# A change to a kernel

A Trainium2 kernel in raw Bass. Each change is traced through the code before it is run; then its result is given, and at the end why.

## The reference

~~~python
import numpy as np
import jax
import jax.numpy as jnp
def _softmax(x, axis=-1):
    return jax.nn.softmax(x, axis=axis)
def _gelu(x):
    return jax.nn.gelu(x, approximate=True)
def _silu(x):
    return jax.nn.silu(x)
def _sigmoid(x):
    return jax.nn.sigmoid(x)
def _layernorm(x, axis=-1, eps=1e-05):
    m = jnp.mean(x, axis=axis, keepdims=True)
    v = jnp.var(x, axis=axis, keepdims=True)
    return (x - m) / jnp.sqrt(v + eps)
def _scatter_add(tgt, idx, src, axis=0):
    return tgt.at[idx].add(src)
def _segment_sum(src, seg, n):
    return jax.ops.segment_sum(src, seg, n)
kernel_name = 'mk_gnn_resnorm_d1_gnn_r8_602edb'
def setup_inputs(seed: int=0):
    np.random.seed(seed)
    _w = jnp.asarray
    def _rec_inputs():
        import jax
        import jax.numpy as jnp
        _gk = jax.random.key(seed)
        x = -0.0003713 + 1 * jax.random.normal(jax.random.fold_in(_gk, 1), (6250, 128), jnp.float32)
        _s = jax.random.randint(jax.random.fold_in(_gk, 2), (50000,), 0, 6250, jnp.int32)
        _d = jax.random.randint(jax.random.fold_in(_gk, 3), (50000,), 0, 6250, jnp.int32)
        _loop = jnp.arange(6250, dtype=jnp.int32)
        src = jnp.concatenate([_s, _d, _loop])
        dst = jnp.concatenate([_d, _s, _loop])
        _o = jnp.argsort(dst, stable=True)
        src = src[_o]
        dst = dst[_o]
        edge_attr_64 = 0.000102155 + 1.00015 * jax.random.normal(jax.random.fold_in(_gk, 11), (106250, 64), jnp.float32)
        edge_weight = jax.random.uniform(jax.random.fold_in(_gk, 13), (106250,), jnp.float32, 0.0, 0.999999)
        return (x, src, dst, edge_attr_64, edge_weight)
    x, src, dst, edge_attr_64, edge_weight = _rec_inputs()
    def _L0_gnn_setup():
        import jax, jax.numpy as jnp
        import numpy as np
        N_NODES = 12500
        N_EDGES = 62500
        IN_CH = 128
        EDGE_CH = 64
        def _glorot(key, shape):
            fan_in, fan_out = (shape[0], shape[1])
            lim = (6.0 / (fan_in + fan_out)) ** 0.5
            return jax.random.uniform(key, shape, jnp.float32, -lim, lim)
        key = jax.random.key(seed)
        ks = jax.random.split(key, 14)
        x = jax.random.normal(ks[0], (N_NODES, IN_CH), jnp.float32)
        edge_index = jax.random.randint(ks[1], (2, N_EDGES), 0, N_NODES, jnp.int64)
        edge_attr = jax.random.normal(ks[2], (N_EDGES, EDGE_CH), jnp.float32)
        timestamps = jax.random.uniform(ks[3], (N_EDGES,), jnp.float32)
        We1 = _glorot(ks[4], (EDGE_CH, 2 * EDGE_CH))
        be1 = jnp.zeros((2 * EDGE_CH,), jnp.float32)
        We2 = _glorot(ks[5], (2 * EDGE_CH, IN_CH))
        be2 = jnp.zeros((IN_CH,), jnp.float32)
        Wt = _glorot(ks[6], (1, IN_CH))
        bt = jnp.zeros((IN_CH,), jnp.float32)
        Wn1 = _glorot(ks[7], (2 * IN_CH, IN_CH))
        bn1 = jnp.zeros((IN_CH,), jnp.float32)
        Wn2 = _glorot(ks[8], (IN_CH, IN_CH))
        bn2 = jnp.zeros((IN_CH,), jnp.float32)
        return {'x': x, 'edge_index': edge_index, 'edge_attr': edge_attr, 'timestamps': timestamps, 'We1': We1, 'be1': be1, 'We2': We2, 'be2': be2, 'Wt': Wt, 'bt': bt, 'Wn1': Wn1, 'bn1': bn1, 'Wn2': Wn2, 'bn2': bn2}
    _L0_gnn_all = _L0_gnn_setup()
    _L0_gnn_in = {k: v for k, v in _L0_gnn_all.items() if k in ('We1', 'be1', 'We2', 'be2', 'Wt', 'bt', 'Wn1', 'bn1', 'Wn2', 'bn2')}
    del _L0_gnn_all
    return {'x': x, 'src': src, 'dst': dst, 'edge_attr_64': edge_attr_64, 'edge_weight': edge_weight, 'L0_gnn_We1': _L0_gnn_in['We1'], 'L0_gnn_be1': _L0_gnn_in['be1'], 'L0_gnn_We2': _L0_gnn_in['We2'], 'L0_gnn_be2': _L0_gnn_in['be2'], 'L0_gnn_Wt': _L0_gnn_in['Wt'], 'L0_gnn_bt': _L0_gnn_in['bt'], 'L0_gnn_Wn1': _L0_gnn_in['Wn1'], 'L0_gnn_bn1': _L0_gnn_in['bn1'], 'L0_gnn_Wn2': _L0_gnn_in['Wn2'], 'L0_gnn_bn2': _L0_gnn_in['bn2']}
def reference(x, src, dst, edge_attr_64, edge_weight, L0_gnn_We1, L0_gnn_be1, L0_gnn_We2, L0_gnn_be2, L0_gnn_Wt, L0_gnn_bt, L0_gnn_Wn1, L0_gnn_bn1, L0_gnn_Wn2, L0_gnn_bn2):
    import jax
    import jax.numpy as jnp
    def _L0_gnn_ref(x, edge_index, edge_attr, timestamps, We1, be1, We2, be2, Wt, bt, Wn1, bn1, Wn2, bn2):
        import jax, jax.numpy as jnp
        import numpy as np
        N_NODES = 12500
        N_EDGES = 62500
        IN_CH = 128
        EDGE_CH = 64
        def _glorot(key, shape):
            fan_in, fan_out = (shape[0], shape[1])
            lim = (6.0 / (fan_in + fan_out)) ** 0.5
            return jax.random.uniform(key, shape, jnp.float32, -lim, lim)
        ts = timestamps[:, None]
        ef = jax.nn.relu(edge_attr @ We1 + be1) @ We2 + be2
        tw = jax.nn.sigmoid(ts @ Wt + bt)
        ef = ef * tw
        row, col = (edge_index[0], edge_index[1])
        combined = jnp.concatenate([x[row], ef], axis=1)
        msg = jax.nn.relu(combined @ Wn1 + bn1) @ Wn2 + bn2
        out = jax.ops.segment_sum(msg, col, num_segments=x.shape[0])
        return out + x
    edge_index = jnp.stack([src, dst])
    x = _layernorm(x + _L0_gnn_ref(x, edge_index, edge_attr_64, edge_weight, L0_gnn_We1, L0_gnn_be1, L0_gnn_We2, L0_gnn_be2, L0_gnn_Wt, L0_gnn_bt, L0_gnn_Wn1, L0_gnn_bn1, L0_gnn_Wn2, L0_gnn_bn2), axis=-1)
    return x
_drawn_inputs = setup_inputs
def setup_inputs(seed=0):
    import zlib
    import numpy as np
    out = dict(_drawn_inputs(seed))
    spreads = {'L0_gnn_be1': (0.0, 0.1),
     'L0_gnn_be2': (0.0, 0.1),
     'L0_gnn_bt': (0.0, 0.678),
     'L0_gnn_bn1': (0.0, 0.1),
     'L0_gnn_bn2': (0.0, 0.1)}
    factors = {'edge_weight': 8.0, 'L0_gnn_Wt': 7.903}
    for name, (base, spread) in spreads.items():
        noise = np.random.default_rng([zlib.crc32(name.encode()), seed]).standard_normal(out[name].shape)
        drawn = base * np.exp(spread * noise) if base else spread * noise
        out[name] = jnp.asarray(drawn.astype(out[name].dtype))
    for name, factor in factors.items():
        out[name] = (out[name] * factor).astype(out[name].dtype)
    return out
~~~

## The kernel

This version passes the check below. Parts that the changes do not touch are left out, as marked.

~~~python
from contextlib import ExitStack
import concourse.bass as bass
from concourse import mybir
ALU = mybir.AluOpType
ACT = mybir.ActivationFunctionType
AX_X = mybir.AxisListType.X
F32 = mybir.dt.float32
BF16 = mybir.dt.bfloat16
I32 = mybir.dt.int32
DVE_ENGINE = mybir.EngineType.DVE
PE_ENGINE = mybir.EngineType.PE
# ... lines 12 to 18 stand in the diff
EPS = 1e-5
NT = 125
BT = 4
XCH = 10
PARTS = 3
ORDER = [0, 2, 1, 3]
def gnn_kernel(nc, x, src, dst, edge_attr, edge_weight, We1, be1, We2, be2, Wt, bt, Wn1, bn1, Wn2, bn2, out):
    N, C = x.shape
    E, F = edge_attr.shape
    SUPERS = 1 + E // SE
    G = SUPERS * SG
# ... lines 30 to 36 stand in the diff
    CHUNKS = NTILES // XCH
    ZERO = -(-(N + W) // len(BLOCKS))
    assert C == P and F == 64 and E % SE and SUPERS % 2 == 0 and P < G <= 2 * P
    assert N % NT == 0 and NTILES % XCH == 0 and 0 < SHARED <= GE
    table = nc.dram_tensor("node_table", (N, C), F32).ap()
    t_parts = nc.dram_tensor("t_parts", (PARTS, G, GE), BF16).ap()
    spans_dram = nc.dram_tensor("spans_dram", (G, 2), I32).ap()
    with ExitStack() as ctx:
# ... lines 45 to 48 left out
        def sem(name):
            return ctx.enter_context(nc.semaphore(name))
        ident = sb("ident", [P, P])
        ones_parts = sb("ones_parts", [PARTS, P], BF16)
        node_ids = sb("node_ids", [P, N + W])
        we1 = sb("we1", [P, C])
        we2 = sb("we2", [P, C])
        wn1 = sb("wn1", [P, 2, C])
        wn2 = sb("wn2", [P, C])
        be1_c, be2_c, wt_c, bt_c = (sb(n, [P, 1]) for n in ("be1_c", "be2_c", "wt_c", "bt_c"))
        bn1_all = sb("bn1_all", [P, C])
        bn2_all = sb("bn2_all", [P, C])
        x_sb = sb("x_sb", [NT, NTILES, C])
        table_sb = sb("table_sb", [NT, 3, BT, C])
        sums = sb("sums", [P, N + W])
        counts = sb("counts", [P, N + W])
        zero_c = sb("zero_c", [P, 1])
        stats = sb("stats", [NT, NTILES, 6])
        mean_var = sb("mean_var", [NT, NTILES, 2])
        std, rstd, shift = (sb(n, [NT, NTILES]) for n in ("std", "rstd", "shift"))
        eps_c = sb("eps_c", [P, 1])
        src_rows = sb("src_rows", [P, 2, GE], I32)
        dst_rows = sb("dst_rows", [P, 2, GE], I32)
        t_split = sb("t_split", [P, 2, PARTS, GE], BF16)
        span_f = sb("span_f", [P, 2, 2])
        span_i = sb("span_i", [P, 2, 2], I32)
        src_e = sb("src_e", [P, G + BODY, TILES])
        dst_e = sb("dst_e", [P, G, TILES])
        spans = sb("spans", [1, G, 2], I32)
        widths = sb("widths", [1, G])
        widest = sb("widest", [1, SUPERS], I32)
        ea = [sb(f"ea{i}", [P, SG, TILES * F]) for i in range(2)]
        tp = [sb(f"tp{i}", [PARTS, SG, GE], BF16) for i in range(2)]
# ... lines 82 to 94 left out
        ids_f = h[:, 0:4, :].rearrange("p (a b) e -> p a b e", a=2)
        t_left = h[:, 4:6, :]
        t_rows = h[:, 6:8, :]
        xT = efw[:, :, :].rearrange("p b (t n) -> p b t n", t=BT)
        psT = psum("psT", [P, 2, P])
        psH = psum("psH", [P, 2, 512])
        psB = psum("psB", [P, GE])
        psE = psum("psE", [P, GE])
# ... lines 103 to 110 stand in the diff
        edges_in = [sem(f"edges_in{i}") for i in range(2)]
        gather_in = [sem(f"gather_in{i}") for i in range(BODY)]
        y_out = sem("y_out")
        ident_ready, ones_ready, node_ids_ready, tables_zero = (
            sem(n) for n in ("ident_ready", "ones_ready", "node_ids_ready", "tables_zero"))
        xg_ps, xgT_ready = sem("xg_ps"), sem("xgT_ready")
        xT_ps, xT_ready, table_ps, table_ready = (sem(n) for n in ("xT_ps", "xT_ready", "table_ps", "table_ready"))
        src_cast, dst_cast, dst_masked = sem("src_cast"), sem("dst_cast"), sem("dst_masked")
        ids_ps, src_e_ready, dst_e_ready = sem("ids_ps"), sem("src_e_ready"), sem("dst_e_ready")
        split_step, span_found, span_ready, spans_ready = (
            sem(n) for n in ("split_step", "span_found", "span_ready", "spans_ready"))
        idx_ready = sem("idx_ready")
        eaT_ps, eaT_ready, h1_ps, h1_ready = (sem(n) for n in ("eaT_ps", "eaT_ready", "h1_ps", "h1_ready"))
        t_ps, tw_ready, ef_ps, efw_ready = (sem(n) for n in ("t_ps", "tw_ready", "ef_ps", "efw_ready"))
        msg_ps, pre_ready, h_ready = (sem(n) for n in ("msg_ps", "pre_ready", "h_ready"))
        onehot_ready, hits_ready, counts_added = (sem(n) for n in ("onehot_ready", "hits_ready", "counts_added"))
        sum_ps, sums_added = sem("sum_ps"), sem("sums_added")
        more_onehot, more_hits, more_counted, more_sum, more_added = (
            sem(n) for n in ("more_onehot", "more_hits", "more_counted", "more_sum", "more_added"))
        y_ps, y_ready, stats_ready, moments_ready = (sem(n) for n in ("y_ps", "y_ready", "stats_ready", "moments_ready"))
        std_ready, rstd_ready, shift_ready, y_done = (sem(n) for n in ("std_ready", "rstd_ready", "shift_ready", "y_done"))
        block = ctx.enter_context(nc.Block())
        x_tiles = x.rearrange("(t n) c -> n t c", n=NT)
        out_tiles = out.rearrange("(t n) c -> n t c", n=NT)
        table_tiles = table.rearrange("(t n) c -> n t c", n=NT)
        def wait(eng, semaphore, value):
            if not (isinstance(value, int) and value <= 0):
                eng.wait_ge(semaphore, value)
        def live(i, k, lag):
            return not isinstance(i, int) or (k >= lag if i == 0 else k < lag)
# ... lines 141 to 147 stand in the diff
                    step(i, k)
            for k in range(depth):
                step(TURNS, k)
        def span_of(engine, g):
            return (nc.values_load(spans[0:1, bass.ds(g, 1), 0], engines=(engine,), min_val=0, max_val=N - 1),
                    nc.values_load(spans[0:1, bass.ds(g, 1), 1], engines=(engine,), min_val=0, max_val=N - 1))
        def least_of(engine, g):
            return nc.values_load(spans[0:1, bass.ds(g, 1), 0], engines=(engine,), min_val=0, max_val=N - 1)
        def by_group(a):
# ... lines 157 to 198 stand in the diff
            for c in range(CHUNKS):
                sp.wait_ge(y_done, (c + 1) * XCH)
                sp.dma_start(out_tiles[:, c * XCH:(c + 1) * XCH, :],
                             x_sb[:, c * XCH:(c + 1) * XCH, :]).then_inc(y_out, 16)
            sp.wait_ge(y_out, 16 * CHUNKS)
        @block.gpsimd
        def _(pool):
            pool.memset(ident[:, :], 0.0).then_inc(ident_ready, 1)
# ... lines 207 to 209 left out
            pool.iota(node_ids[:, 0:P], pattern=[[1, P]], base=0, channel_multiplier=0,
                      allow_small_or_imprecise_dtypes=True).then_inc(node_ids_ready, 1)
            pool.memset(ones_parts[:, :], 1.0).then_inc(ones_ready, 1)
            pool.memset(eps_c[:, :], EPS).then_inc(ones_ready, 1)
            pool.memset(zero_c[:, :], 0.0).then_inc(ones_ready, 1)
            pool.memset(sums[:, :], 0.0).then_inc(tables_zero, 1)
            def gather_group(slot, q, rows):
                place = slot * SG + q
                for n in range(q * TILES, (q + 1) * TILES):
                    t = n - q * TILES
                    pool.indirect_dma_start(
                        gathered[:, place, t * C:(t + 1) * C], None, rows,
                        bass.IndirectOffsetOnAxis(idx[slot][:, n:n + 1], 0)).then_inc(gather_in[place], 16)
            for place in range(BODY):
                slot, q = place // SG, place % SG
                if q == 0:
                    pool.wait_ge(idx_ready, slot + 1)
                if place == RAW:
                    for r in range(3):
                        pool.wait_ge(table_out[r], 16 * len(BLOCKS[r::3]))
                gather_group(slot, q, x if place < RAW else table)
            with pool.Fori(1, TURNS) as i:
                for slot in range(2):
                    m = i * 2 + slot
                    pool.wait_ge(idx_ready, m + 1)
                    pool.nop(nofuse=True)
                    for q in range(SG):
                        pool.wait_ge(pre_ready, (m - 2) * SG + (q + 1))
                        pool.nop(nofuse=True)
# ... lines 239 to 275 stand in the diff
                    act.wait_ge(eaT_ps, g + 1)
                    wait(act, h1_ps, g - 1)
                    nc.scalar.activation(eaT[:, k % 2, :, :], psT[:, :, :], ACT.Copy).then_inc(eaT_ready, 1)
                if live(i, k, 1):
                    g = i * BODY + (k - 1)
                    act.wait_ge(h1_ps, g + 1)
                    wait(act, ef_ps, g - 1)
                    nc.scalar.activation(h1[:, (k - 1) % 2, :, :], psH[:, :, 0:GE // 2], ACT.Relu,
                                         bias=be1_c[:, :]).then_inc(h1_ready, 1)
                    act.wait_ge(t_ps, g + 1)
                    wait(act, efw_ready, g - 1)
                    nc.scalar.activation(tw[:, (k - 1) % 2, :], psB[:, :], ACT.Sigmoid, bias=bt_c[:, :],
                                         scale=wt_c[:, :]).then_inc(tw_ready, 1)
                if raw(i, k - 2):
                    act.wait_ge(xg_ps, k - 1)
                    wait(act, msg_ps, k - 2)
                    nc.scalar.activation(xgT[:, :], psX[:, :], ACT.Copy).then_inc(xgT_ready, 1)
                if live(i, k, 3):
                    g = i * BODY + (k - 3)
                    act.wait_ge(pre_ready, g + 1)
# ... lines 296 to 301 stand in the diff
            def normalize(b):
                t0, n = BLOCKS[b]
                act.wait_ge(shift_ready, b + 1)
                for t in range(t0, t0 + n):
                    nc.scalar.activation(x_sb[:, t, :], x_sb[:, t, :], ACT.Identity, bias=shift[:, t:t + 1],
                                         scale=rstd[:, t:t + 1]).then_inc(y_done, 1)
            act.wait_ge(ones_ready, 2)
            for b, (t0, n) in enumerate(BLOCKS):
                act.wait_ge(moments_ready, (t0 + n))
                nc.scalar.activation(std[:, t0:t0 + n], mean_var[:, t0:t0 + n, 1], ACT.Sqrt,
                                     bias=eps_c[0:NT, :]).then_inc(std_ready, 1)
                if b >= 1:
                    normalize(b - 1)
# ... lines 315 to 330 stand in the diff
                    pe.wait_ge(x_in[c], 16)
# ... lines 332 to 338 stand in the diff
                pe.wait_ge(xT_ready, b + 1)
# ... lines 340 to 358 stand in the diff
                wide = nc.values_load(widest[0:1, bass.ds(m, 1)], engines=(PE_ENGINE,), min_val=0, max_val=N - 1)
                with pe.If(wide >= W):
                    wait(pe, sums_added, g)
                    for q in range(SG):
                        lo, hi = span_of(PE_ENGINE, m * SG + q)
                        with pe.If(hi - lo >= W):
                            with pe.Fori(lo + W, hi + 1, W):
# ... lines 366 to 368 left out
                                for t in range(TILES):
                                    mm = nc.tensor.matmul(psA[:, 0:W], h[:, place + q, t * C:(t + 1) * C],
                                                          onehot_more[:, t, :], start=(t == 0), stop=(t == TILES - 1))
                                mm.then_inc(more_sum, 1)
                                pe.wait_ge(more_added, n)
            def step(i, k):
                if live(i, k, 0) and not (isinstance(i, int) and i == TURNS):
                    g = i * BODY + k
                    if k % SG == 0:
                        pe.wait_ge(edges_in[k // SG], i * 32 + 32)
                    wait(pe, eaT_ready, g)
                    for a in range(2):
                        mm = nc.tensor.transpose(psT[:, a, :], ea[k // SG][:, k % SG, a * P:(a + 1) * P], ident[:, :])
                    mm.then_inc(eaT_ps, 1)
                if live(i, k, 1):
# ... lines 384 to 386 left out
                    for a in range(2):
                        mm = nc.tensor.matmul(psH[:, a, 0:GE // 2], we1[a * F:(a + 1) * F, :],
                                              eaT[a * F:(a + 1) * F, (k - 1) % 2, :, :], start=True, stop=True)
                    mm.then_inc(h1_ps, 1)
                    wait(pe, tw_ready, g)
                    nc.tensor.matmul(psB[:, :], ones_parts[:, :], tp[(k - 1) // SG % 2][:, (k - 1) % SG, :],
                                     start=True, stop=True).then_inc(t_ps, 1)
# ... lines 394 to 399 left out
                if raw(i, k - 2):
                    place = k - 2
                    pe.wait_ge(gather_in[place], 16 * TILES)
                    wait(pe, xgT_ready, place)
                    for t in range(TILES):
                        mm = nc.tensor.transpose(psX[:, t * P:(t + 1) * P], gathered[:, place, t * C:(t + 1) * C],
                                                 ident[:, :])
                    mm.then_inc(xg_ps, 1)
                if live(i, k, 3):
# ... lines 409 to 413 left out
                    for t in range(TILES):
                        at = slice(t * P, (t + 1) * P)
                        mm = nc.tensor.matmul(psM[:, at], efw[:, (k - 3) % 2, at], wn1[:, 1, :],
                                              start=True, stop=not raw(i, k - 3))
                        if raw(i, k - 3):
                            mm = nc.tensor.matmul(psM[:, at], xgT[:, at], wn1[:, 0, :], start=False, stop=True)
                    mm.then_inc(msg_ps, 1)
                if live(i, k, 4):
                    g = i * BODY + (k - 4)
                    pe.wait_ge(h_ready, g + 1)
                    if k % SG == SG - 1:
                        more_windows(i * 2 + (k - 4) // SG, g, (k - 4) // SG % 2 * SG)
                    pe.wait_ge(onehot_ready, g + 1)
                    wait(pe, sums_added, g)
                    for t in range(TILES):
# ... lines 429 to 438 stand in the diff
            for b, (t0, n) in enumerate(BLOCKS):
                if b >= 2:
# ... lines 441 to 480 stand in the diff
                left = t_left[0:R, b, :]
                if s >= 2:
                    dve.wait_ge(split_step, s - 1)
                if part == 0:
                    ins = nc.vector.tensor_copy(
                        left.rearrange("g (o i p) -> g o i p", o=2, i=2),
                        t_rows[0:R, b, :].rearrange("g (p i o) -> g o i p", i=2, o=2))
                elif part % 2:
                    ins = nc.vector.tensor_copy(t_split[0:R, b, part // 2, :], left)
# ... lines 490 to 525 stand in the diff
            dve.reg_mov(windows, 0)
            def find_hits(to, lo, g):
                return nc.vector.tensor_tensor(
                    to, node_ids[:, bass.ds(lo, W)].rearrange("p (a w) -> p a w", a=1).to_broadcast([P, TILES, W]),
                    dst_e[:, bass.ds(g, 1), :].rearrange("p a t -> p (a t)").rearrange("p (t a) -> p t a", a=1)
                    .to_broadcast([P, TILES, W]), ALU.is_equal)
            def add_tiles(to, hot):
# ... lines 533 to 536 left out
            def more_windows(m, g, counted):
                wide = nc.values_load(widest[0:1, bass.ds(m, 1)], engines=(DVE_ENGINE,), min_val=0, max_val=N - 1)
                with dve.If(wide >= W):
                    wait(dve, sums_added, g)
                    wait(dve, counts_added, counted)
                    for q in range(SG):
                        lo, hi = span_of(DVE_ENGINE, m * SG + q)
                        with dve.If(hi - lo >= W):
                            with dve.Fori(lo + W, hi + 1, W) as at:
                                dve.reg_add(windows, windows, 1)
                                n = dve.snap(windows, min_val=1)
                                find_hits(onehot_more[:, :, :], at, m * SG + q).then_inc(more_onehot, 1)
# ... lines 549 to 553 left out
                                add_at(sums, at, psA[:, 0:W]).then_inc(more_added, 1)
# ... lines 555 to 557 left out
            def step(i, k):
                if live(i, k, 3):
                    g = i * BODY + (k - 3)
                    least[(k - 3) % BODY] = lo = least_of(DVE_ENGINE, g)
                    wait(dve, sum_ps, g - 1)
                    find_hits(onehot[:, (k - 3) % 2, :, :], lo, g).then_inc(onehot_ready, 1)
                if live(i, k, 2):
                    g = i * BODY + (k - 2)
                    dve.wait_ge(ef_ps, g + 1)
                    dve.wait_ge(tw_ready, g + 1)
                    wait(dve, msg_ps, g - 1)
                    nc.vector.scalar_tensor_tensor(efw[:, (k - 2) % 2, :], psE[:, :], be2_c[:, :], tw[:, (k - 2) % 2, :],
                                                   ALU.add, ALU.mult).then_inc(efw_ready, 1)
                if live(i, k, 3):
                    g = i * BODY + (k - 3)
                    dve.wait_ge(onehot_ready, g + 1)
                    add_tiles(hits[:, (k - 3) % 2, :], onehot[:, (k - 3) % 2, :, :]).then_inc(hits_ready, 1)
                    dve.wait_ge(msg_ps, g + 1)
                    place = (k - 3) % BODY
                    dve.wait_ge(gather_in[place], (i if k < 3 else i + 1) * (16 * TILES))
                    wait(dve, h_ready, g - 1)
                    tiled = "p (t c) -> p t c"
                    if raw(i, k - 3):
                        rest = bn1_all[:, :].rearrange("p (a c) -> p a c", a=1).to_broadcast([P, TILES, C])
                    else:
                        rest = gathered[:, place, :].rearrange(tiled, c=C)
                    nc.vector.tensor_tensor(pre[:, (k - 3) % 2, :].rearrange(tiled, c=C),
                                            psM[:, :].rearrange(tiled, c=C), rest, ALU.add).then_inc(pre_ready, 1)
                    if place % SG == SG - 1 and not (isinstance(i, int) and i == TURNS):
                        stage_indices(i * 2 + (k - 3) // SG + 2, place // SG)
                    dve.wait_ge(hits_ready, g + 1)
                    wait(dve, counts_added, g)
                    add_at(counts, lo, hits[:, (k - 3) % 2, :]).then_inc(counts_added, 1)
                if live(i, k, 4):
                    g = i * BODY + (k - 4)
                    if k % SG == SG - 1:
                        last = isinstance(i, int) and i == TURNS
                        more_windows(i * 2 + (k - 4) // SG, g, G if last else g + 2)
                    lo = least_of(DVE_ENGINE, g) if k == 0 or (k - 4) % BODY not in least else least[(k - 4) % BODY]
                    dve.wait_ge(sum_ps, g + 1)
                    wait(dve, sums_added, g)
                    add_at(sums, lo, psA[:, 0:W]).then_inc(sums_added, 1)
            main_loop(dve, step, 4)
            def rescale(b):
                t0, n = BLOCKS[b]
                at = slice(t0, t0 + n)
                dve.wait_ge(std_ready, b + 1)
                nc.vector.reciprocal(rstd[:, at], std[:, at]).then_inc(rstd_ready, 1)
                dve.wait_ge(rstd_ready, b + 1)
                nc.vector.scalar_tensor_tensor(shift[:, at], mean_var[:, at, 0], -1.0, rstd[:, at], ALU.mult, ALU.mult)\
                    .then_inc(shift_ready, 1)
            for b, (t0, n) in enumerate(BLOCKS):
# ... lines 610 to 616 stand in the diff
                    nc.vector.bn_stats(stats[:, t, :], x_sb[:, t, :]).then_inc(stats_ready, 1)
                for t in range(t0, t0 + n):
                    dve.wait_ge(stats_ready, t + 1)
                    nc.vector.bn_aggr(mean_var[:, t, :], stats[:, t, :]).then_inc(moments_ready, 1)
                if b >= 1:
                    rescale(b - 1)
            rescale(len(BLOCKS) - 1)
# ... lines 624 to 642 left out
~~~

## The check

Each version is built for the chip and then run in the instruction-level simulator with its race detector on. The run must end, and the outputs must be finite and agree with the reference within bounds. A version can fail by a data race, a semaphore race, a deadlock, NaN or inf, wrong values, a read of memory that it has not written, or a refusal by the build. The simulator fills memory that was never written with NaN and refuses most reads of bytes that still belong to an earlier tile.

## Change 1, to the kernel above

~~~diff
--- before.py
+++ after.py
@@ -12,7 +12,6 @@
 P = 128
 TILES = 4
 GE = TILES * P
-N_WEIGHTS = 11
 SG = 4
 SE = SG * GE
 W = 64
@@ -30,7 +29,8 @@
     SHARED = SUPERS * SE - E
     BODY = 2 * SG
     TURNS = SUPERS // 2
-    RAW = BODY - 3
+    RAW = BODY - 2
+    EARLY = 2
     ROWS = [P, G - P]
     NTILES = N // NT
     BLOCKS = [(t, min(BT, NTILES - t)) for t in range(0, NTILES, BT)]
@@ -103,8 +103,9 @@
         psM = psum("psM", [P, GE])
         psA = psum("psA", [P, 512])
         psX = psum("psX", [P, 512])
-        banks = [psE, psM]
-        weights_in, src_in, dst_in, t_in = (sem(n) for n in ("weights_in", "src_in", "dst_in", "t_in"))
+        xT_banks, table_banks = [psX, psE], [psM, psA]
+        y_banks = [psE, psM]
+        wn1_in, weights_in, src_in, dst_in, t_in = (sem(n) for n in ("wn1_in", "weights_in", "src_in", "dst_in", "t_in"))
         x_in = [sem(f"x_in{i}") for i in range(CHUNKS)]
         table_out = [sem(f"table_out{i}") for i in range(3)]
         t_out, span_out, spans_in = sem("t_out"), sem("span_out"), sem("spans_in")
@@ -141,7 +142,7 @@
         def raw(i, g):
             return isinstance(i, int) and i == 0 and 0 <= g < RAW
         def main_loop(eng, step, depth):
-            for k in range(BODY):
+            for k in range(EARLY, BODY):
                 step(0, k)
             with eng.Fori(1, TURNS) as i:
                 for k in range(BODY):
@@ -157,42 +158,70 @@
             return [a[E - SE:E].rearrange("(g e) -> g e", e=GE),
                     a[0:(P - SG) * GE].rearrange("(g e) -> g e", e=GE),
                     a[(P - SG) * GE:(G - SG) * GE].rearrange("(g e) -> g e", e=GE)]
+        col, row = "(c a) -> c a", "(a c) -> a c"
+        loads_first = [(wn1[:, :, :], Wn1.rearrange("(a k) c -> k a c", k=P)),
+                       (bn1_all[:, :], bn1.rearrange(row, a=1).to_broadcast([P, C]))]
+        loads_act = [(we1[0:F, :], We1), (we1[F:2 * F, :], We1), (be1_c[:, :], be1.rearrange(col, a=1)),
+                     (we2[:, :], We2)]
+        loads_sp = [(bt_c[:, :], bt.rearrange(col, a=1)), (wt_c[:, :], Wt.rearrange("a c -> c a")),
+                    (be2_c[:, :], be2.rearrange(col, a=1)), (wn2[:, :], Wn2),
+                    (bn2_all[:, :], bn2.rearrange(row, a=1).to_broadcast([P, C]))]
+        N_WEIGHTS = len(loads_act) + len(loads_sp)
         @block.sync
         def _(sp):
-            def load_rows(tile, a, landed):
-                last, first, second = by_group(a)
-                sp.dma_start(tile[0:SG, 0, :], last).then_inc(landed, 16)
-                sp.dma_start(tile[SG:P, 0, :], first).then_inc(landed, 16)
-                sp.dma_start(tile[0:ROWS[1], 1, :], second).then_inc(landed, 16)
-            load_rows(src_rows, src, src_in)
-            for c in range(CHUNKS):
+            def load_x(c):
                 sp.dma_start(x_sb[:, c * XCH:(c + 1) * XCH, :],
                              x_tiles[:, c * XCH:(c + 1) * XCH, :]).then_inc(x_in[c], 16)
-                if c == 0:
-                    load_rows(dst_rows, dst, dst_in)
-                if c == 1:
-                    load_rows(t_rows, edge_weight, t_in)
-            sp.wait_ge(span_ready, 2)
-            for b in range(2):
-                sp.dma_start(spans_dram[b * P:b * P + ROWS[b], :], span_i[0:ROWS[b], b, :]).then_inc(span_out, 16)
-            sp.wait_ge(span_out, 32)
-            sp.dma_start(spans[:, :, :], spans_dram.rearrange("(a g) k -> a g k", a=1)).then_inc(spans_in, 16)
-            sp.wait_ge(split_step, 12)
-            for b in range(2):
-                sp.dma_start(t_parts[:, b * P:b * P + ROWS[b], :].rearrange("k g e -> g k e"),
-                             t_split[0:ROWS[b], b, :, :]).then_inc(t_out, 16)
-            def load_super(m, slot, start):
-                if not isinstance(m, int):
-                    sp.wait_ge(eaT_ps, (m - 1) * SG)
-                    sp.wait_ge(t_ps, (m - 1) * SG)
+            def load_rows(tile, a, landed, parts=(0, 1, 2)):
+                last, first, second = by_group(a)
+                places = [(tile[0:SG, 0, :], last), (tile[SG:P, 0, :], first), (tile[0:ROWS[1], 1, :], second)]
+                for n in parts:
+                    sp.dma_start(*places[n]).then_inc(landed, 16)
+            load_rows(src_rows, src, src_in, (0, 1))
+            load_x(0)
+            load_rows(src_rows, src, src_in, (2,))
+            load_rows(dst_rows, dst, dst_in)
+            load_x(1)
+            load_x(2)
+            load_rows(t_rows, edge_weight, t_in)
+            for c in range(3, CHUNKS):
+                load_x(c)
+            for to, of in loads_sp:
+                sp.dma_start(to, of).then_inc(weights_in, 16)
+            def load_edges(slot, start):
                 sp.dma_start(ea[slot][:, :, :],
                              edge_attr[bass.ds(start, SE), :].rearrange("(g p j) f -> p g (j f)", p=P, j=TILES))\
                     .then_inc(edges_in[slot], 16)
-                if isinstance(m, int) and m == 0:
+            def load_t(m, slot):
+                sp.dma_start(tp[slot][:, :, :], t_parts[:, bass.ds(m * SG, SG), :]).then_inc(edges_in[slot], 16)
+            for b, (t0, n) in enumerate(BLOCKS):
+                sp.wait_ge(table_ready, b + 1)
+                sp.dma_start(table_tiles[:, t0:t0 + n, :], table_sb[:, b % 3, 0:n, :])\
+                    .then_inc(table_out[b % 3], 16)
+                if b == 1:
+                    sp.wait_ge(span_ready, 2)
+                    for r in range(2):
+                        sp.dma_start(spans_dram[r * P:r * P + ROWS[r], :], span_i[0:ROWS[r], r, :])\
+                            .then_inc(span_out, 16)
+                if b == 4:
+                    sp.wait_ge(span_out, 32)
+                    sp.dma_start(spans[:, :, :], spans_dram.rearrange("(a g) k -> a g k", a=1)).then_inc(spans_in, 16)
+                    load_edges(0, E - SE)
+                if b == 5:
+                    sp.wait_ge(split_step, 12)
+                    for r in range(2):
+                        sp.dma_start(t_parts[:, r * P:r * P + ROWS[r], :].rearrange("k g e -> g k e"),
+                                     t_split[0:ROWS[r], r, :, :]).then_inc(t_out, 16)
+                if b == 8:
                     sp.wait_ge(t_out, 32)
-                sp.dma_start(tp[slot][:, :, :], t_parts[:, bass.ds(m * SG, SG), :]).then_inc(edges_in[slot], 16)
-            load_super(0, 0, E - SE)
-            load_super(1, 1, 0)
+                    load_t(0, 0)
+            load_edges(1, 0)
+            load_t(1, 1)
+            def load_super(m, slot, start):
+                sp.wait_ge(eaT_ps, (m - 1) * SG)
+                sp.wait_ge(t_ps, (m - 1) * SG)
+                load_edges(slot, start)
+                load_t(m, slot)
             with sp.Fori(1, TURNS) as i:
                 load_super(i * 2, 0, i * (2 * SE) - SE)
                 load_super(i * 2 + 1, 1, i * (2 * SE))
@@ -239,37 +268,16 @@
                         gather_group(slot, q, table)
         @block.scalar
         def _(act):
-            col, row = "(c a) -> c a", "(a c) -> a c"
-            loads = [(wn1[:, :, :], Wn1.rearrange("(a k) c -> k a c", k=P)),
-                     (bn1_all[:, :], bn1.rearrange(row, a=1).to_broadcast([P, C])),
-                     (we1[0:F, :], We1), (we1[F:2 * F, :], We1), (we2[:, :], We2),
-                     (be1_c[:, :], be1.rearrange(col, a=1)), (be2_c[:, :], be2.rearrange(col, a=1)),
-                     (bt_c[:, :], bt.rearrange(col, a=1)), (wt_c[:, :], Wt.rearrange("a c -> c a")),
-                     (wn2[:, :], Wn2), (bn2_all[:, :], bn2.rearrange(row, a=1).to_broadcast([P, C]))]
-            assert len(loads) == N_WEIGHTS
-            for to, of in loads:
+            for to, of in loads_first:
+                act.dma_start(to, of).then_inc(wn1_in, 16)
+            for to, of in loads_act:
                 act.dma_start(to, of).then_inc(weights_in, 16)
-            def store_table(b):
-                t0, n = BLOCKS[b]
-                act.wait_ge(table_ready, b + 1)
-                act.dma_start(table_tiles[:, t0:t0 + n, :], table_sb[:, b % 3, 0:n, :])\
-                    .then_inc(table_out[b % 3], 16)
-            for b, (t0, n) in enumerate(BLOCKS):
-                act.wait_ge(xT_ps, b + 1)
-                if b >= 2:
-                    act.wait_ge(table_ps, b - 1)
-                nc.scalar.activation(xT[:, b % 2, 0:n, 0:NT],
-                                     psH[:, b % 2, :].rearrange("p (t n) -> p t n", t=BT)[:, 0:n, 0:NT],
-                                     ACT.Copy).then_inc(xT_ready, 1)
+            act.wait_ge(ones_ready, 3)
+            nc.scalar.activation(std[:, 0:1], zero_c[0:NT, :], ACT.Sigmoid)
+            def zero_counts(b):
                 at = slice(b * ZERO, min(N + W, (b + 1) * ZERO))
-                if b == 0:
-                    act.wait_ge(ones_ready, 3)
                 nc.scalar.activation(counts[:, at], zero_c[:, :].to_broadcast([P, at.stop - at.start]), ACT.Copy)\
                     .then_inc(tables_zero, 1)
-                if b >= 1:
-                    store_table(b - 1)
-            store_table(len(BLOCKS) - 1)
-            act.wait_ge(weights_in, 16 * N_WEIGHTS)
             def step(i, k):
                 if live(i, k, 0) and not (isinstance(i, int) and i == TURNS):
                     g = i * BODY + k
@@ -296,6 +304,18 @@
                     if (k - 3) % SG == 0:
                         wait(act, sum_ps, g - SG)
                     nc.scalar.activation(h[:, (k - 3) % BODY, :], pre[:, (k - 3) % 2, :], ACT.Relu).then_inc(h_ready, 1)
+            for b, (t0, n) in enumerate(BLOCKS):
+                act.wait_ge(xT_ps, b + 1)
+                if b >= 2:
+                    act.wait_ge(table_ps, b - 1)
+                nc.scalar.activation(xT[:, b % 2, 0:n, 0:NT],
+                                     xT_banks[b % 2][:, :].rearrange("p (t n) -> p t n", t=BT)[:, 0:n, 0:NT],
+                                     ACT.Copy).then_inc(xT_ready, 1)
+                zero_counts(b)
+                if b == len(BLOCKS) - 3:
+                    act.wait_ge(weights_in, 16 * N_WEIGHTS)
+                if b >= len(BLOCKS) - EARLY:
+                    step(0, b - (len(BLOCKS) - EARLY))
             act.wait_ge(split_step, 12)
             act.wait_ge(ids_ps, 4)
             main_loop(act, step, 3)
@@ -315,16 +335,16 @@
             normalize(len(BLOCKS) - 1)
         @block.tensor
         def _(pe):
-            def transpose_ids(a, b, bank):
+            def transpose_ids(a, b):
                 rows = ids_f[0:ROWS[b], a, b, :].rearrange("g (p j) -> g j p", j=TILES)
                 for q, j in enumerate(ORDER):
-                    mm = nc.tensor.transpose(bank[:, q * P:q * P + ROWS[b]], rows[:, j, :],
+                    mm = nc.tensor.transpose(psH[:, b, q * P:q * P + ROWS[b]], rows[:, j, :],
                                              ident[0:ROWS[b], 0:ROWS[b]])
                 mm.then_inc(ids_ps, 1)
             pe.wait_ge(ident_ready, 2)
-            pe.wait_ge(src_cast, 2)
-            transpose_ids(0, 0, psX)
-            transpose_ids(0, 1, psA)
+            for b in range(2):
+                pe.wait_ge(src_cast, b + 1)
+                transpose_ids(0, b)
             def transpose_x(b):
                 t0, n = BLOCKS[b]
                 for c in range(t0 // XCH, (t0 + n - 1) // XCH + 1):
@@ -332,7 +352,8 @@
                 if b >= 2:
                     pe.wait_ge(xT_ready, b - 1)
                 for q in range(n):
-                    mm = nc.tensor.transpose(psH[:, b % 2, q * P:q * P + NT], x_sb[:, t0 + q, :], ident[0:NT, 0:NT])
+                    mm = nc.tensor.transpose(xT_banks[b % 2][:, q * P:q * P + NT], x_sb[:, t0 + q, :],
+                                             ident[0:NT, 0:NT])
                 mm.then_inc(xT_ps, 1)
             def multiply_x(b):
                 t0, n = BLOCKS[b]
@@ -340,19 +361,9 @@
                 if b >= 2:
                     pe.wait_ge(table_ready, b - 1)
                 for q in range(n):
-                    mm = nc.tensor.matmul(banks[b % 2][0:NT, q * P:(q + 1) * P], xT[:, b % 2, q, 0:NT], wn1[:, 0, :],
+                    mm = nc.tensor.matmul(table_banks[b % 2][0:NT, q * P:(q + 1) * P], xT[:, b % 2, q, 0:NT], wn1[:, 0, :],
                                           start=True, stop=True)
                 mm.then_inc(table_ps, 1)
-            transpose_x(0)
-            pe.wait_ge(weights_in, 16 * N_WEIGHTS)
-            for b in range(len(BLOCKS)):
-                if b + 1 < len(BLOCKS):
-                    transpose_x(b + 1)
-                multiply_x(b)
-            pe.wait_ge(dst_masked, 1)
-            for b, bank in enumerate((psX, psA)):
-                pe.wait_ge(src_e_ready, b + 1)
-                transpose_ids(1, b, bank)
             windows = pe.alloc_register("pe_windows")
             pe.reg_mov(windows, 0)
             def more_windows(m, g, place):
@@ -429,10 +440,26 @@
                         mm = nc.tensor.matmul(psA[:, 0:W], h[:, (k - 4) % BODY, t * C:(t + 1) * C],
                                               onehot[:, (k - 4) % 2, t, :], start=(t == 0), stop=(t == TILES - 1))
                     mm.then_inc(sum_ps, 1)
-            pe.wait_ge(dst_e_ready, 2)
+            transpose_x(0)
+            pe.wait_ge(wn1_in, 32)
+            for b in range(len(BLOCKS)):
+                if b + 1 < len(BLOCKS):
+                    transpose_x(b + 1)
+                multiply_x(b)
+                if b == 3:
+                    pe.wait_ge(dst_masked, 1)
+                    for r in range(2):
+                        pe.wait_ge(src_e_ready, r + 1)
+                        transpose_ids(1, r)
+                if b == len(BLOCKS) - EARLY - 1:
+                    pe.wait_ge(weights_in, 16 * N_WEIGHTS)
+                    pe.wait_ge(dst_e_ready, 2)
+                    pe.wait_ge(ones_ready, 1)
+                if 0 <= b - (len(BLOCKS) - EARLY - 1) < EARLY:
+                    step(0, b - (len(BLOCKS) - EARLY - 1))
+            pe.wait_ge(xT_ready, len(BLOCKS))
             pe.wait_ge(table_ready, len(BLOCKS))
             pe.wait_ge(spans_ready, 2)
-            pe.wait_ge(ones_ready, 1)
             main_loop(pe, step, 4)
             pe.wait_ge(sums_added, G)
             pe.wait_ge(counts_added, G)
@@ -441,40 +468,40 @@
                     pe.wait_ge(y_ready, b - 1)
                 for q in range(n):
                     at = slice((t0 + q) * NT, (t0 + q + 1) * NT)
-                    rows = banks[b % 2][0:NT, q * P:(q + 1) * P]
+                    rows = y_banks[b % 2][0:NT, q * P:(q + 1) * P]
                     nc.tensor.matmul(rows, sums[:, at], wn2[:, :], start=True, stop=False)
                     mm = nc.tensor.matmul(rows, counts[:, at], bn2_all[:, :], start=False, stop=True)
                 mm.then_inc(y_ps, 1)
         @block.vector
         def _(dve):
-            for a, rows, landed, cast in ((0, src_rows, src_in, src_cast), (1, dst_rows, dst_in, dst_cast)):
-                dve.wait_ge(landed, 48)
-                for b in range(2):
-                    nc.vector.tensor_copy(ids_f[0:ROWS[b], a, b, :], rows[0:ROWS[b], b, :]).then_inc(cast, 1)
-            nc.vector.memset(src_e[:, G:G + BODY, :], 0.0)
-            def spread(ids, b, bank, ready):
+            def cast(a, rows, b, done):
+                nc.vector.tensor_copy(ids_f[0:ROWS[b], a, b, :], rows[0:ROWS[b], b, :]).then_inc(done, 1)
+            def spread(ids, b, ready):
                 nc.vector.tensor_copy(ids[:, b * P:b * P + ROWS[b], :].rearrange("p g q -> p q g"),
-                                      bank[:, :].rearrange("p (q g) -> p q g", q=TILES)[:, :, 0:ROWS[b]])\
+                                      psH[:, b, :].rearrange("p (q g) -> p q g", q=TILES)[:, :, 0:ROWS[b]])\
                     .then_inc(ready, 1)
             def stage_indices(m, slot):
                 nc.vector.tensor_copy(idx[slot][:, :], src_e[:, bass.ds(m * SG, SG), :].rearrange("p g q -> p (g q)"))\
                     .then_inc(idx_ready, 1)
-            for b, bank in enumerate((psX, psA)):
-                dve.wait_ge(ids_ps, b + 1)
-                spread(src_e, b, bank, src_e_ready)
-            dve.wait_ge(src_e_ready, 2)
+            nc.vector.memset(src_e[:, G:G + BODY, :], 0.0)
+            dve.wait_ge(src_in, 48)
+            for b in range(2):
+                cast(0, src_rows, b, src_cast)
+            dve.wait_ge(ids_ps, 1)
+            spread(src_e, 0, src_e_ready)
+            dve.wait_ge(src_e_ready, 1)
             stage_indices(0, 0)
             stage_indices(1, 1)
+            dve.wait_ge(ids_ps, 2)
+            spread(src_e, 1, src_e_ready)
+            dve.wait_ge(dst_in, 48)
+            for b in range(2):
+                cast(1, dst_rows, b, dst_cast)
             dve.wait_ge(dst_cast, 2)
-            for b in range(2):
+            def find_spans(b):
                 for n, op in enumerate((ALU.min, ALU.max)):
                     nc.vector.tensor_reduce(span_f[0:ROWS[b], b, n:n + 1], ids_f[0:ROWS[b], 1, b, :], AX_X, op)\
                         .then_inc(span_found, 1)
-            dve.wait_ge(span_found, 4)
-            for b in range(2):
-                nc.vector.tensor_copy(span_i[0:ROWS[b], b, :], span_f[0:ROWS[b], b, :]).then_inc(span_ready, 1)
-            nc.vector.memset(ids_f[0:1, 1, 0, 0:SHARED], -1.0).then_inc(dst_masked, 1)
-            dve.wait_ge(t_in, 48)
             def split_t(s):
                 b, part = s % 2, s // 2
                 R = ROWS[b]
@@ -490,36 +517,51 @@
                 else:
                     ins = nc.vector.tensor_tensor(left, left, t_split[0:R, b, part // 2 - 1, :], ALU.subtract)
                 ins.then_inc(split_step, 1)
-            dve.wait_ge(weights_in, 16 * N_WEIGHTS)
+            def double_ids(n):
+                have = P << n
+                more = min(have, N + W - have)
+                if more > 0:
+                    dve.wait_ge(node_ids_ready, 1 + n)
+                    nc.vector.tensor_scalar(node_ids[:, have:have + more], node_ids[:, 0:more], float(have), None,
+                                            ALU.add).then_inc(node_ids_ready, 1)
+            dve.wait_ge(wn1_in, 32)
             for b, (t0, n) in enumerate(BLOCKS):
-                if b < 12:
-                    split_t(b)
                 dve.wait_ge(table_ps, b + 1)
                 if b >= 3:
                     dve.wait_ge(table_out[b % 3], b // 3 * 16)
                 nc.vector.tensor_tensor(table_sb[:, b % 3, 0:n, :],
-                                        banks[b % 2][0:NT, 0:n * C].rearrange("p (t c) -> p t c", c=C),
+                                        table_banks[b % 2][0:NT, 0:n * C].rearrange("p (t c) -> p t c", c=C),
                                         bn1_all[0:NT, :].rearrange("p (a c) -> p a c", a=1).to_broadcast([NT, n, C]),
                                         ALU.add).then_inc(table_ready, 1)
-            doublings = 0
-            for b, bank in enumerate((psX, psA)):
-                dve.wait_ge(ids_ps, b + 3)
-                spread(dst_e, b, bank, dst_e_ready)
-            dve.wait_ge(spans_in, 16)
-            nc.vector.tensor_tensor(widths[:, :], spans[:, :, 1], spans[:, :, 0], ALU.subtract).then_inc(spans_ready, 1)
-            dve.wait_ge(spans_ready, 1)
-            nc.vector.tensor_reduce(widest[:, :], widths[:, :].rearrange("a (m g) -> a m g", g=SG), AX_X, ALU.max)\
-                .then_inc(spans_ready, 1)
+                if b == 0:
+                    find_spans(0)
+                if b == 1:
+                    find_spans(1)
+                    dve.wait_ge(span_found, 4)
+                    for r in range(2):
+                        nc.vector.tensor_copy(span_i[0:ROWS[r], r, :], span_f[0:ROWS[r], r, :]).then_inc(span_ready, 1)
+                    nc.vector.memset(ids_f[0:1, 1, 0, 0:SHARED], -1.0).then_inc(dst_masked, 1)
+                    dve.wait_ge(t_in, 48)
+                if 2 <= b < 6:
+                    for s in range((b - 2) * 3, (b - 1) * 3):
+                        split_t(s)
+                if b == 6:
+                    for r in range(2):
+                        dve.wait_ge(ids_ps, 3 + r)
+                        spread(dst_e, r, dst_e_ready)
+                if b == 7:
+                    dve.wait_ge(spans_in, 16)
+                    nc.vector.tensor_tensor(widths[:, :], spans[:, :, 1], spans[:, :, 0], ALU.subtract)\
+                        .then_inc(spans_ready, 1)
+                    dve.wait_ge(spans_ready, 1)
+                    nc.vector.tensor_reduce(widest[:, :], widths[:, :].rearrange("a (m g) -> a m g", g=SG), AX_X,
+                                            ALU.max).then_inc(spans_ready, 1)
+                if b >= 6:
+                    double_ids(b - 6)
+            doublings = next(n for n in range(16) if P << n >= N + W)
+            dve.wait_ge(node_ids_ready, 1 + doublings)
             dve.wait_ge(dst_e_ready, 2)
-            have = P
-            dve.wait_ge(node_ids_ready, 1)
-            while have < N + W:
-                more = min(have, N + W - have)
-                nc.vector.tensor_scalar(node_ids[:, have:have + more], node_ids[:, 0:more], float(have), None, ALU.add)\
-                    .then_inc(node_ids_ready, 1)
-                have += more
-                doublings += 1
-                dve.wait_ge(node_ids_ready, 1 + doublings)
+            dve.wait_ge(weights_in, 16 * N_WEIGHTS)
             dve.wait_ge(tables_zero, 1 + len(BLOCKS))
             dve.wait_ge(spans_ready, 2)
             windows = dve.alloc_register("dve_windows")
@@ -610,7 +652,7 @@
                 rows = x_sb[:, t0:t0 + n, :]
                 dve.wait_ge(y_ps, b + 1)
                 nc.vector.scalar_tensor_tensor(rows, rows, 2.0,
-                                               banks[b % 2][0:NT, 0:n * C].rearrange("p (t c) -> p t c", c=C),
+                                               y_banks[b % 2][0:NT, 0:n * C].rearrange("p (t c) -> p t c", c=C),
                                                ALU.mult, ALU.add).then_inc(y_ready, 1)
                 dve.wait_ge(y_ready, b + 1)
                 for t in range(t0, t0 + n):
~~~

### Trace

1. The diff, in order.
   - Constants: `N_WEIGHTS` moves; `RAW` goes from `BODY - 3` to `BODY - 2`; `EARLY = 2` is new.
   - PSUM: `xT_banks` are psX and psE, `table_banks` are psM and psA, `y_banks` are psE and psM; ids use psH. New semaphore `wn1_in`.
   - `main_loop` starts its prologue at `EARLY`.
   - SP: loads reordered, part of the weights taken over, plus table stores, span and t round trips, and first edge loads.
   - ACT: first weight loads, a dummy Sigmoid into std, `zero_counts`, xT copies, two early steps.
   - PE: ids into psH, second ids at b == 3, early steps at b = 10 and 11.
   - DVE: the dst spreads, spans, splits and doublings are spread over the table loop.
   - Tail: bank names only.

2. Numbers: N = 6250, NTILES = 50, 13 BLOCKS (the last has 2 tiles), SUPERS = 52, G = 208, ROWS = [128, 80], SHARED = 246, BODY = 8, TURNS = 26, RAW = 6 (was 5), ZERO = 486, N_WEIGHTS = 4 + 5 = 9.

3. RAW. Pool gathers `x if place < RAW else table`, so places 0 to 5 receive raw x rows and only 6 and 7 receive table rows. The table wait sits at place 6, before the first table read, so DRAM order holds. Who turns raw rows into x@Wn1 + bn1? PE does so under `if raw(i, k - 3)` with xgT, and DVE adds bn1_all under the same test. Both need `isinstance(i, int) and i == 0`. By hand for `live(i, k, 3)`:
   - i = 0, k = 3: group 0, raw(0, 0) true.
   - i = 0, k = 5: group 2, true.
   - i = 0, k = 7: group 4, true. This is the last prologue step.
   - Group 5 comes at `i * BODY + (k - 3)` with i = 1, k = 0. That is inside `with eng.Fori(1, TURNS) as i`, where i is not an int, and k - 3 = -3. raw is false twice over.

   With the old RAW = 5 the raw groups were exactly 0 to 4.

4. Group 5 followed through. At i = 0, k = 7 `raw(i, k - 2)` is raw(0, 5), true: PE transposes gathered[:, 5] into psX and ACT copies it to xgT after msg_ps >= 5. At i = 1, k = 0 PE issues only `efw[...] , wn1[:, 1, :]` with `stop=not raw(i, k - 3)`, which is True, so the xgT product is never added. DVE takes `rest = gathered[:, place, :]` with place = (-3) % 8 = 5, and `gather_in[5]` >= 1 * 64 is met. That buffer holds x[src], not table[src]. So pre = ef@Wn1_bottom + x[src], where x[src]@Wn1_top + bn1 belongs. The values are finite and every byte was written. Could the omitted 409-413 repair it? The printed matmuls and the printed choice of `rest` decide the arithmetic, so no.

5. Size. Group 5 is edges 512 to 1023 of the dst-sorted list. At 17 edges per node that covers about 30 nodes. Their summed messages come from a wrong pre-activation of order one, 128 channels wide, and LayerNorm keeps the difference of order one. That is far above rounding.

6. Does something else stop the run first? Slot reuse for group 5: the second gather into place 5 waits `pre_ready` >= (3 - 2) * 4 + 2 = 6, which is group 5's own pre. DVE reached that after msg_ps >= 6, and PE's transpose of place 5 precedes that matmul in program order; the Trainium skill's TensorE page states that matmuls start and complete in program order. Closed. For xgT, ACT's overwrite waits msg_ps >= k - 2 = 5, which is past group 4's use.

7. Early steps and deadlock. PE at b = 10 does transpose_x(11), multiply_x(10), its waits, then step(0, 0), which needs edges_in[0] >= 32. SP supplies the second 16 at b == 8 after table_ready 9 and t_out 32; t_out needs split_step 12, which DVE finishes at b == 5. ACT at b = 11 copies xT first (xT_ps 12, table_ps 10), then waits eaT_ps 1. PE at b = 11 needs xT_ready 12, given before ACT's step(0, 0). Its step(0, 1) needs eaT_ready 1, given by that step. PE at b = 12 needs xT_ready 13; ACT's copy needs xT_ps 13 and table_ps 11, both earlier. No cycle on the printed lines; 384-386 are left out. DVE's steps 0 and 1 are empty, since its lags are 2 and more.

8. Table ring. DVE at b = 3 waits table_out[0] >= 16 (store 0), at b = 7 table_out[1] >= 32 (stores 1 and 4), at b = 12 table_out[0] >= 64 (stores 0, 3, 6, 9). SP's span_ready wait at b == 1 comes after store 1 and is met by DVE's b == 1 work. spans_in at DVE b == 7 comes from SP b == 4. Store b + 3 is issued only after store b's wait, so the increments cannot mix.

9. PSUM. psH carries ids 1 and 2, which DVE spreads; `src_e_ready` r + 1 precedes each refill. PE waits dst_e_ready 2 before step(0, 1) writes psH. psX and psE are protected by `xT_ready` 13, psM and psA by `table_ready` 13, before main_loop. efw, which xT aliases, is first written by DVE after ef_ps 1, later on PE than multiply_x(12).

10. Aliases of h. ids_f lies in places 0 to 3 and t in 4 to 7. ACT's first h write is at k = 3, after split_step 12 and ids_ps 4. The -1 memset follows span_found 4, and PE waits dst_masked.

11. Counts. `double_ids(0..5)` adds 6 increments, n = 6 gives a negative `more`, doublings = 6 and the wait is 7. tables_zero is 1 + 13 from Pool and ACT. weights_in is waited only at its full 144, wn1_in at its full 32. src_e groups 128 and up are read only after DVE's ids_ps 4 wait, and PE had waited src_e_ready 2 before that.

12. Dummy Sigmoid: zero_c is written before ones_ready 3. std[:, 0:1] is rewritten by Sqrt on the same engine, only after moments_ready, which depends on later ACT increments. It is an SBUF operand and an allowed function. Closed.

13. Weighing: the synchronisation closes on the printed lines, while group 5 gets untransformed x rows on every schedule. The forecast is a run that ends with finite, wrong rows for roughly 30 nodes.

Verdict before the run: it gives wrong values (chance of passing: 3 in 100).

### Result

The version gave wrong values.

~~~text
output 0 (6250, 128): relative error 3.025e-02 (under 2e-2 is asked for); farthest at (34, 109): 1.3963695764541626 for -0.32290640473365784
~~~

## Trying a fix

Steps 3 to 5 of the trace found this: `RAW = BODY - 2` makes group 5 raw although the prologue finishes only groups 0 to 4. The farthest row, 34, lies among the nodes of edges 512 to 1023, as computed there. Only this count is wrong.

~~~diff
--- before.py
+++ after.py
@@ -30,5 +30,5 @@
     BODY = 2 * SG
     TURNS = SUPERS // 2
-    RAW = BODY - 2
+    RAW = BODY - 3
     EARLY = 2
     ROWS = [P, G - P]
~~~

With RAW at 5, place 5 is gathered from `table`, which is what the loop's first turn expects, and PE and ACT drop its unused transpose and copy. Pool now waits for the table stores before place 5; those stores depend on no gather, so no cycle arises. `EARLY` and the bank split stay. A fault in the left-out lines, hidden by the wrong values, is the remaining risk. Chance of passing: 92 in 100.

The patched version passed the check.

The run confirms that with `RAW` back at 5 the outputs meet the bounds and the run ends; the patched version was not run on a chip. The patch cures the fault. It gives up the sixth raw group: Pool again waits for the table stores before place 5. `EARLY`, the bank moves and the reordered loads stay. It does not prove each of those hunks alone, and no other printed place needs mending.

## Why change 1 failed

The deciding rule comes from the code: the gather source and the raw test must agree for every group at every stage. The prologue ends at k = 7 and the message stage lags by 3, so it reaches `BODY - 3` groups. The old `RAW` was exactly that number, which protected these lines. A chip running the failing version's instructions would compute the same wrong formula (not run).

The trace in hindsight. The forecast was right. Steps 3 and 4 decided it and hold; the reported row bears out step 5's edge range. The failing run ended with finite but wrong values, and the farthest row is one of group 5's nodes, so the omitted lines 409-413 did not repair group 5. No hang was reported. The synchronisation findings of steps 7 to 12, including step 7's, which had to leave lines 384-386 open, are supported by the patched version, which keeps the early steps, bank moves and reordered loads and differs only in `RAW`. It does not settle chip behaviour there.

To carry over. When a constant selects which groups take a special input in a software-pipelined prologue, check that the last such group reaches every later stage that treats this input specially while that stage's compile-time test still holds, counting the stage lag. A stage that treats both kinds of group alike may run later, in the loop.
